# A change to a kernel

A Trainium2 kernel in raw Bass. Each change is traced through the code before it is run; then its result is given, and at the end why.

## The inputs

From the reference program:

~~~python
kernel_name = 'mk_cond_seq_d2_seqx_r4_4bc551'
~~~

The reference program's inputs, by name, type and shape:

~~~text
x: float32 [2, 1024, 288]
cond_1152: float32 [2, 288]
L0_cond_W_qkv: float32 [288, 864]
L0_cond_b_qkv: float32 [864]
L0_cond_W_proj: float32 [288, 288]
L0_cond_b_proj: float32 [288]
L0_cond_W_fc1: float32 [288, 1152]
L0_cond_b_fc1: float32 [1152]
L0_cond_W_fc2: float32 [1152, 288]
L0_cond_b_fc2: float32 [288]
L0_cond_W_ada: float32 [288, 1728]
L0_cond_b_ada: float32 [1728]
L1_cond_qkv_w: float32 [288, 864]
L1_cond_qkv_b: float32 [864]
L1_cond_proj_w: float32 [288, 288]
L1_cond_proj_b: float32 [288]
L1_cond_fc1_w: float32 [288, 1152]
L1_cond_fc1_b: float32 [1152]
L1_cond_fc2_w: float32 [1152, 288]
L1_cond_fc2_b: float32 [288]
L1_cond_ada_w: float32 [288, 1728]
L1_cond_ada_b: float32 [1728]
~~~

## The kernel

This version passes the check below. Parts that the changes do not touch are left out, as marked.

~~~python
from contextlib import ExitStack
import concourse.bass as bass
from concourse import mybir
F32 = mybir.dt.float32
F16 = mybir.dt.float16
BF16 = mybir.dt.bfloat16
ALU = mybir.AluOpType
ACT = mybir.ActivationFunctionType
AX = mybir.AxisListType
P = 128
B, L, C = 2, 1024, 288
H, D = 16, 18
FF = 4 * C
NT = B * L // P
TB = L // P
KB = 2
R = C - KB * P
EPS = 1e-6
HS, WS = 16.0, 64.0
UN = 1.0 / (HS * WS)
HG = 4
NG = B * H // HG
PARTS = 6
MR = 96
MROWS = 3 * HG
SK = PARTS * D + MROWS
# ... lines 27 to 29 left out
VW = 32
NW_QKV, NW_FC1, NW_FC2 = 3 * C, FF, C
def hidden_blocks_kernel(nc, x, cond, qkv_w, qkv_b, proj_w, proj_b, fc1_w, fc1_b, fc2_w, fc2_b,
                         ada_w, ada_b, identity, ones_rows, lo_rows, max_rows, zeros, out):
    gelus = [ACT.Gelu_apprx_tanh, ACT.Gelu]
    with ExitStack() as ctx:
        def sb(name, shape, dt=F32):
            return ctx.enter_context(nc.sbuf_tensor(name, shape, dt))
        def sem(name):
            return ctx.enter_context(nc.semaphore(name))
# ... lines 40 to 42 left out
        stacks = sb("stacks", [P, 2, 2, HG, L], BF16)
        stage = sb("stage", [P, 2, TB, HG, SK], BF16)
# ... lines 45 to 47 left out
        w_qkv = sb("w_qkv", [P, 5, NW_QKV], F16)
# ... lines 49 to 51 left out
        w_raw = sb("w_raw", [P, FF])
        w_mask = sb("w_mask", [P, FF], F16)
        ada = sb("ada", [P, B, 6, C])
# ... lines 55 to 76 left out
        cond_t = sb("cond_t", [96, 3 * B])
        silu_t = sb("silu_t", [96, 3 * B])
# ... lines 79 to 88 left out
        free2 = stacks[:].rearrange("p a m h n -> p (a m h n)")
# ... lines 90 to 92 left out
        ada_next = v_sb[:].rearrange("p t h d -> p (t h d)")[:, 0:B * 6 * C].rearrange(
            "p (b s n) -> p b s n", b=B, s=6)
        free3 = qk_sb[:].rearrange("p t n -> p (t n)")
        ada_w_sb = free3[0:96, 0:3 * 6 * C].rearrange("p (k n) -> p k n", k=3)
        ada_b_sb = free3[:, 3 * 6 * C:4 * 6 * C]
        cond_bc = free3[0:96, 4 * 6 * C:4 * 6 * C + 6 * P].rearrange("p (k n) -> p k n", n=P)
        bn_first = free3[:, 4 * 6 * C + 6 * P:4 * 6 * C + 6 * P + 6 * NT].rearrange("p (t n) -> p t n", n=6)
        ps = ctx.enter_context(nc.psum_tensor("ps", [P, 8, 512], F32))
        def bank(i):
            return ps[:, i, :]
# ... lines 103 to 108 stand in the diff
        free4 = stage[:].rearrange("p m t h s -> p (m t h s)").bitcast(F32)
        free5 = v_group[:].rearrange("p u k h d -> p (u k h d)")
        qk_prod = free2[:, 0:2 * D * H * H].bitcast(F32)
        qk_pair = free2[:, 2 * D * H * H:3 * D * H * H].bitcast(F32)
        ev_low = free4[:, 0:H // 2 * C]
        ev_high = [free4[:, H // 2 * C:H // 2 * C + H // 4 * C],
                   free5[:, 0:H // 4 * C]]
        head_s = free5[:, H // 4 * C:H // 4 * C + H * H].rearrange("p (h k) -> p h k", h=H)
        head_e = [o_cols[:, i, 0:H * H].rearrange("p (h k) -> p h k", h=H) for i in range(2)]
        head_max = o_cols[:, 0, H * H:H * H + H]
        head_sum = [o_cols[:, 0, H * H + H * (i + 1):H * H + H * (i + 2)] for i in range(2)]
        head_rec = [o_cols[:, 1, H * H + H * i:H * H + H * (i + 1)] for i in range(2)]
        turned_out = nc.dram_tensor("turned_out", (B, H, L, D), F32, kind="Internal").ap()
        qk_mult, qk_paired, qk_summed = sem("qk_mult"), sem("qk_paired"), sem("qk_summed")
        head_top, head_sub, head_exp = sem("head_top"), sem("head_sub"), sem("head_exp")
        head_total, head_inv = sem("head_total"), sem("head_inv")
# ... lines 125 to 131 stand in the diff
        stat_raw, stat_agg, stat_ready, rstd_ready = (sem("stat_raw"), sem("stat_agg"), sem("stat_ready"),
                                                      sem("rstd_ready"))
        xn_done = [sem(f"xn_done{i}") for i in range(3)]
        h_ready = [sem(f"h_ready{i}") for i in range(3)]
        hi_ready = [sem(f"hi_ready{i}") for i in range(3)]
        lo_ready = [sem(f"lo_ready{i}") for i in range(3)]
        turned = [sem(f"turned{i}") for i in range(3)]
# ... lines 139 to 145 stand in the diff
        scores_ready, probs_ready, pv_done = sem("scores_ready"), sem("probs_ready"), sem("pv_done")
        o_copied, o_turned, recip_done, o_ready = (sem("o_copied"), sem("o_turned"), sem("recip_done"),
                                                   sem("o_ready"))
        proj_mm, proj_y, x_mid = sem("proj_mm"), sem("proj_y"), sem("x_mid")
        fc1_mm, g_ready, g_hi, g_split = sem("fc1_mm"), sem("g_ready"), sem("g_hi"), sem("g_split")
        fc2_mm, fc2_y, fc2_g, x_new = sem("fc2_mm"), sem("fc2_y"), sem("fc2_g"), sem("x_new")
        out_done = sem("out_done")
        N_CONST = 8
        CONSTS = 16 * 4
        FULL, MIXED = 1, 6
        def weight_jobs(l):
            jobs = []
            for w, b, dst, n, done in ((qkv_w[l], qkv_b[l], w_qkv, NW_QKV, (qkv_mm, NT * l)),
                                       (proj_w[l], proj_b[l], w_proj, C, (proj_mm, NT * l)),
                                       (fc1_w[l], fc1_b[l], w_fc1, NW_FC1, (fc1_mm, 4 * FT * l))):
                for k in range(KB):
                    jobs.append(([(slice(0, P), w[k * P:(k + 1) * P, :])], n, dst[:, k, :], dst[:, KB + k, :], done))
                src = [(slice(R * i, R * i + R), w[KB * P:C, :]) for i in range(3)]
                src += [(slice(3 * R + i, 3 * R + i + 1), b.rearrange("(a n) -> a n", a=1)) for i in range(2)]
                src += [(slice(3 * R + 2, P), zeros[0:R - 2, 0:n])]
                jobs.append((src, n, dst[:, 4, :], None, done))
            fc2_v = fc2_w[l].rearrange("(f p) n -> p f n", p=P)
            for f0, f1 in ((0, 4), (4, 8), (8, 9)):
                n = (f1 - f0) * C
                jobs.append(([(slice(0, P), fc2_v[:, f0:f1, :])], n,
                             w_fc2[:, 0, f0:f1, :].rearrange("p f n -> p (f n)"),
                             w_fc2[:, 1, f0:f1, :].rearrange("p f n -> p (f n)"), (fc2_mm, NT * l)))
            return jobs
        JOBS = [weight_jobs(l) for l in range(2)]
        NJ = len(JOBS[0])
        QKV_JOBS, PROJ_JOBS, FC1_JOBS = 3, 6, 9
        ACT_JOBS = [(0, i) for i in range(QKV_JOBS)] + [(1, i) for i in range(QKV_JOBS, NJ)]
        LAG = 6
        FIRST, LAST = 8, NT
        PEELED = [n for n in range(NT + LAG + 1) if n < FIRST or n >= LAST]
        JOB_AT = {PEELED[i + 1]: QKV_JOBS + i for i in range(NJ - QKV_JOBS)}
# ... lines 182 to 187 stand in the diff
        def scaled(l, i):
            return sum(2 + (JOBS[a][b][3] is None) for a, b in ACT_JOBS[0:ACT_JOBS.index((l, i)) + 1])
        SLOTS = 2 * KT
        FIRST_SIDE, END_SIDE, M_SLOT = 1, SLOTS - 2, SLOTS - 2
        side = []
        for j in range(HG):
            for i in range(2 * TB):
                if i in (4, 8) and j + 1 < HG:
                    side.append(("T", i // 4 - 1, j + 1))
                side.append(("S", j, i // 2, i % 2))
        cut = [len(side) * n // (END_SIDE - FIRST_SIDE) for n in range(END_SIDE - FIRST_SIDE + 1)]
        def slot_side(n):
            if n == 0:
                return [("T", 0, 0), ("T", 1, 0)], [], []
            if n == M_SLOT:
                return [], [], [("M",)]
            if n > M_SLOT:
                return [], [], []
            steps = side[cut[n - FIRST_SIDE]:cut[n - FIRST_SIDE + 1]]
# ... lines 207 to 212 stand in the diff
        NT_STEPS = 2 * HG
        NS_STEPS = 2 * TB * HG
        O_SLOTS = (SLOTS // QC + 1, 1)
        block = ctx.enter_context(nc.Block())
        @block.sync
        def _(sp):
            def load_ada(l):
                if l:
                    sp.wait_ge(part_step, 2 * PSTEPS * NG * l)
# ... lines 222 to 246 stand in the diff
            load_weights(0, 0, 1)
            sp.dma_start(fc2_bias[:], fc2_b[0].rearrange("(a n) -> a n", a=1).to_broadcast([P, C])
                         ).then_inc(fc2_bias_in, 16)
            load_weights(0, 1, NJ)
            load_ada(1)
            load_weights(1, 0, QKV_JOBS)
            load_weights(1, QKV_JOBS, QKV_JOBS + 1)
            sp.wait_ge(fc2_y, NT)
            sp.dma_start(fc2_bias[:], fc2_b[1].rearrange("(a n) -> a n", a=1).to_broadcast([P, C])
                         ).then_inc(fc2_bias_in, 16)
            load_weights(1, QKV_JOBS + 1, NJ)
            for b in range(B):
                for t in range(TB):
                    sp.wait_ge(head_o, TB * b + t + 1)
                    sp.dma_start(turned_out[b, :, t * P:(t + 1) * P, :].rearrange("h p d -> p h d"),
                                 v_sb[:, TB * b + t, :, 0:D]).then_inc(o_stored, 16)
                sp.wait_ge(o_stored, 16 * TB * (b + 1))
                rows = turned_out[b].rearrange("h (a r) d -> (h a) (r d)", r=H).rearrange(
                    "(t p) (h d) -> p t h d", p=P, h=H)
                for t in range(TB):
                    sp.dma_start(v_sb[:, TB * b + t, :, 0:D], rows[:, t]).then_inc(o_loaded, 16)
            o_v = out.rearrange("b (t p) n -> p (b t) n", p=P)
            for c in range(4):
                sp.wait_ge(x_new, NT + 4 * c + 4)
                sp.dma_start(o_v[:, 4 * c:4 * c + 4, :], x_sb[:, 4 * c:4 * c + 4, :]).then_inc(out_done, 16)
            sp.wait_ge(out_done, 64)
        @block.gpsimd
        def _(pool):
            steps = [0]
            def chain(ins):
                steps[0] += 1
                ins.then_inc(w_step, 1)
                pool.wait_ge(w_step, steps[0])
            def split_weights(l, first, end):
                for i in range(first, end):
                    src, n, dst_hi, dst_lo, (done, count) = JOBS[l][i]
                    pool.wait_ge(w_in, loaded(l, i))
                    if l:
                        pool.wait_ge(done, count)
                    chain(nc.gpsimd.tensor_scalar(w_raw[:, 0:n], w_raw[:, 0:n], WS, None, ALU.mult))
                    chain(nc.gpsimd.tensor_copy(dst_hi, w_raw[:, 0:n]))
                    if dst_lo is None:
                        chain(nc.gpsimd.tensor_scalar(w_mask[:, 0:n], dst_hi, lo_row[:, 0:1], None, ALU.mult))
                        last = nc.gpsimd.tensor_tensor(dst_hi, w_raw[:, 0:n], w_mask[:, 0:n], ALU.subtract)
                    else:
                        last = nc.gpsimd.tensor_tensor(dst_lo, w_raw[:, 0:n], dst_hi, ALU.subtract)
                    last.then_inc(w_ready, 1)
            def finish_weights(l, i):
# ... lines 295 to 303 stand in the diff
                    t = s - 6
                    pool.wait_ge(ev_mult, t + 1)
                    for i in range(2):
                        low = ev_low[:, H // 4 * C * i:H // 4 * C * (i + 1)]
                        nc.gpsimd.tensor_tensor(low, low, ev_high[i], ALU.add).then_inc(ev_paired, 1)
                if not isinstance(s, int) or s < NT:
                    pool.wait_ge(hi_ready[0], NT + s + 1)
                    nc.gpsimd.tensor_tensor(hs[u][:, 1, :], hn[u], hs[u][:, 0, :], ALU.subtract
                                            ).then_inc(lo_ready[0], 1)
                if not isinstance(s, int) or 0 <= s - 3 < NT:
# ... lines 314 to 318 left out
                    nc.gpsimd.tensor_tensor(qk_pair, qk_prod[:, 0:half], qk_prod[:, half:2 * half], ALU.add
# ... lines 320 to 324 left out
            def cut_parts(src, m, order, n):
                st = stage[:, m].rearrange("p t h s -> p (t h) s")
                src4 = src.rearrange("p t (h d) -> p t h d", d=D)
# ... lines 328 to 331 left out
                first = [order.index(i) for i in (1, 2, 3)]
# ... lines 333 to 336 left out
                nc.gpsimd.tensor_tensor(rs4, src4, z4, ALU.add).then_inc(part_step, 1)
                pool.wait_ge(part_step, PSTEPS * n + 1)
                nc.gpsimd.tensor_tensor(at(first[0]), rs, z3, ALU.add).then_inc(part_step, 1)
                pool.wait_ge(part_step, PSTEPS * n + 2)
                nc.gpsimd.tensor_tensor(rs, rs, at(first[0]), ALU.subtract).then_inc(part_step, 1)
                pool.wait_ge(part_step, PSTEPS * n + 3)
                nc.gpsimd.tensor_tensor(at(first[1]), rs, z3, ALU.add).then_inc(part_step, 1)
                pool.wait_ge(part_step, PSTEPS * n + 4)
                last = nc.gpsimd.tensor_tensor(at(first[2]), rs, at(first[1]), ALU.subtract)
                for part in range(PARTS):
# ... lines 347 to 350 left out
                    for lo, hi in pieces:
                        zeros_in = zero_col[:].unsqueeze(1).to_broadcast([P, TB * HG, hi - lo])
                        last = nc.gpsimd.tensor_tensor(at(part, lo, hi), at(f, lo, hi), zeros_in, ALU.add)
                last.then_inc(part_step, 1)
            def add_projection(l, t):
                pool.wait_ge(proj_y, NT * l + t + 1)
                nc.gpsimd.tensor_tensor(x_sb[:, t, :], x_sb[:, t, :], y_sb[:, t % 2, :], ALU.add
# ... lines 358 to 360 left out
            def group_parts(l, p, u, first_round):
# ... lines 362 to 366 left out
                else:
                    pool.wait_ge(stack_turned, NT_STEPS * n)
                for m, order in ((0, (1, 1, 2, 1, 3, 2)), (1, (1, 2, 1, 3, 1, 2))):
                    cols = bass.ds(p * (HG * D) + (1 - m) * C, HG * D)
                    cut_parts(qk_sb[:, TB * u:TB * (u + 1), cols], m, order, 2 * n + m)
                if first_round:
                    pool.wait_ge(v_ready, NT * l + TB * (u + 1))
                else:
                    pool.wait_ge(pv_done, SLOTS * (n - 1))
                nc.gpsimd.tensor_tensor(v_group[:, u, :, :, 0:D + 1],
                                        v_sb[:, TB * u:TB * (u + 1), bass.ds(p * HG, HG), :],
                                        zero_col[:].unsqueeze(1).unsqueeze(1).to_broadcast([P, TB, HG, D + 1]),
                                        ALU.add).then_inc(vg_ready, 1)
            chain(nc.gpsimd.memset(power[:], -0.5))
            chain(nc.gpsimd.memset(zero_col[:], 0.0))
# ... lines 382 to 385 left out
            for i in range(QKV_JOBS):
                finish_weights(0, i)
            for l in range(2):
                if l == 0:
# ... lines 390 to 394 left out
                    split_weights(0, QKV_JOBS, NJ)
# ... lines 396 to 421 left out
                if l == 0:
                    split_weights(1, 0, QKV_JOBS)
                def add_mlp(t):
# ... lines 425 to 429 left out
                    nc.gpsimd.tensor_tensor(x_sb[:, t, :], x_sb[:, t, :], y_sb[:, t % 2, :],
                                            ALU.add).then_inc(x_new, 1)
# ... lines 432 to 439 left out
        def _(dve):
# ... lines 441 to 453 left out
            def statistics(t, n):
# ... lines 455 to 459 left out
                nc.vector.tensor_tensor(mean_var[:, t, :], mv[:, 0, :], eps_pair[:], ALU.add
                                        ).then_inc(stat_ready, 1)
            def normalise(ph, t, u, n, k, b, s):
                nc.vector.scalar_tensor_tensor(xn[u], x_sb[:, t, :], mean_var[:, t, 0:1], ada[:, b, s + 1, :],
                                               ALU.subtract, ALU.mult).then_inc(xn_done[ph], 1)
                dve.wait_ge(rstd_ready, k + 1)
                dve.wait_ge(xn_done[ph], n + 1)
                nc.vector.scalar_tensor_tensor(hn[u], xn[u], rstd[:, bass.ds(t, 1)], ada[:, b, s, :],
                                               ALU.mult, ALU.add).then_inc(h_ready[ph], 1)
            def low_part(ph, i, n):
                dve.wait_ge(hi_ready[ph], n + 1)
                nc.vector.tensor_tensor(hs4[i][:, 1, :], hn[i % 2], hs4[i][:, 0, :], ALU.subtract
                                        ).then_inc(lo_ready[ph], 1)
            def add_ada_bias(l):
                dst = ada_next if l else ada
                dve.wait_ge(ada_in, 32 * (l + 1))
                for i in range(4 * B):
                    b, q = divmod(i, 4)
# ... lines 478 to 484 stand in the diff
                if l:
                    dve.wait_ge(x_new, NT)
                dve.wait_ge(ada_sum, 4 * B * (l + 1))
                nc.vector.tensor_scalar(ada[:, :, 0:4:3, :], src[:, :, 0:4:3, :], HS, None, ALU.mult)
                last = nc.vector.tensor_scalar(ada[:, :, 1:5:3, :], src[:, :, 1:5:3, :], 1.0, HS,
                                               ALU.add, ALU.mult)
                if l:
                    last = nc.vector.tensor_copy(ada[:, :, 2:6:3, :], src[:, :, 2:6:3, :])
                last.then_inc(ada_ready, 1)
# ... lines 494 to 497 left out
            def reduce_scores(g, k, bk):
                j, i = divmod(k, 2 * TB)
                dve.wait_ge(max_mm, NS_STEPS * g + k + 1)
                nc.vector.reduce_max(row_max[:, j, i // 2, i % 2:i % 2 + 1], bank(bk), AX.X
                                     ).then_inc(max_done, 1)
            def split_maxima(g):
# ... lines 504 to 512 left out
                nc.vector.tensor_tensor(rest, neg, at[:, :, :, 0], ALU.subtract).then_inc(split_done, 1)
# ... lines 514 to 516 left out
                nc.vector.tensor_tensor(at[:, :, :, 2], rest, at[:, :, :, 1], ALU.subtract
                                        ).then_inc(parts_ready, 1)
            def place_maxima(g, par, bk):
                dve.wait_ge(max_turned, g + 1)
                for j in range(HG):
                    nc.vector.tensor_copy(stacks[MR:MR + MROWS, par, 1, j, :],
                                          bank16(bk, BF16)[MR:MR + MROWS, :]).then_inc(max_row, 1)
            def normalise_o(g, p, u, c, bk):
                o = bank(bk).rearrange("p (k d) -> p k d", d=VW)
                dve.wait_ge(o_turned, QC * g + c + 1)
                nc.vector.reciprocal(o_recip[:, c].unsqueeze(2), o[:, :, D:D + 1]).then_inc(recip_done, 1)
                dve.wait_ge(recip_done, QC * g + c + 1)
                t0, n = TB * u + TB // QC * c, TB // QC
                nc.vector.tensor_tensor(
                    v_sb[:, t0:t0 + n, bass.ds(p * HG, HG), 0:D],
                    o[:, :, 0:D].rearrange("p (t h) d -> p t h d", h=HG),
                    o_recip[:, c].rearrange("p (t h) -> p t h", h=HG).unsqueeze(3).to_broadcast([P, n, HG, D]),
# ... lines 534 to 544 stand in the diff
                        if done == NS_STEPS:
                            split_maxima(g)
                    elif step[0] == "M":
                        place_maxima(g, par, side_bank(bk))
                    bk += 1
                return bk, done
            def attention_half(l, p, u, bk, with_side, first):
                g, done = NG * l + 2 * p + u, 0
                for n in range(SLOTS):
                    if n == O_SLOTS[0]:
                        normalise_o(g, p, u, 0, side_bank(bk))
                        bk += 1
                    if n == O_SLOTS[1] and not first:
                        normalise_o(g - 1, p if u else p - 1, 1 - u, 1, side_bank(bk))
# ... lines 559 to 562 left out
            def attention():
                bk, done = 0, 0
                for n in range(SLOTS):
# ... lines 566 to 573 left out
                normalise_o(NG - 1, HG - 1, 1, 1, side_bank(bk))
            def take_projection(l, t, u, peeled):
# ... lines 576 to 579 left out
                nc.vector.scalar_tensor_tensor(y_sb[:, u, :], bank(2 + u)[:, 0:C], UN, ada[:, t // TB, 2, :],
                                               ALU.mult, ALU.mult).then_inc(proj_y, 1)
            def proj_low(l, t, u):
                dve.wait_ge(hi_ready[1], NT * l + t + 1)
                nc.vector.scalar_tensor_tensor(hs[u][:, 1, :].rearrange("p (h d) -> p h d", d=D),
                                               v_sb[:, t, :, 0:D], HS,
                                               hs[u][:, 0, :].rearrange("p (h d) -> p h d", d=D),
                                               ALU.mult, ALU.subtract).then_inc(lo_ready[1], 1)
            def proj_step(l, s, u):
# ... lines 589 to 602 left out
                if inside(5):
                    nc.vector.bn_aggr(mv[:, 0, :], bn[:, 0, :]).then_inc(stat_agg, 1)
                    dve.wait_ge(stat_agg, n + 1)
                    nc.vector.tensor_tensor(mean_var[:, s - 5, :], mv[:, 0, :], eps_pair[:], ALU.add
# ... lines 607 to 609 left out
            def mlp_chunk(l, c, last):
                for f in range(FT):
                    n = FT * (4 * l + c) + f
                    if not last and f % 2 == 0:
# ... lines 614 to 619 left out
                    nc.vector.scalar_tensor_tensor(gs[:, f, 1, :], g_sb[f % 2], HS, gs[:, f, 0, :],
                                                   ALU.mult, ALU.subtract).then_inc(g_split, 1)
                for i in range(4 + 2):
                    if i < 4:
# ... lines 624 to 627 left out
                        nc.vector.scalar_tensor_tensor(y_sb[:, i % 2, :], bank(4 + i % 2)[:, 0:C], UN,
                                                       fc2_bias[:], ALU.mult, ALU.add).then_inc(fc2_y, 1)
# ... lines 630 to 642 left out
            def subtract_maxima(t):
                sums = bank(6)[:, 0:H * H].rearrange("p (h k) -> p h k", h=H)
# ... lines 645 to 649 left out
                nc.vector.tensor_tensor(head_s, sums, head_max.unsqueeze(2).to_broadcast([P, H, H]),
                                        ALU.subtract).then_inc(head_sub, 1)
            def weigh_v(t, u):
# ... lines 653 to 655 left out
                nc.vector.tensor_reduce(head_sum[u], head_e[u], AX.X, ALU.add).then_inc(head_total, 1)
                def part(dst, k0, k1):
                    n = k1 - k0
                    return nc.vector.tensor_tensor(
                        dst.rearrange("p (k h d) -> p k h d", k=n, h=H),
# ... lines 661 to 671 left out
            def normalise_heads(t, u):
                dve.wait_ge(head_inv, t + 1)
                dve.wait_ge(ev_summed, t + 1)
                nc.vector.tensor_tensor(v_sb[:, t, :, 0:D], bank(7)[:, 0:C].rearrange("p (h d) -> p h d", d=D),
# ... lines 676 to 684 left out
                    multiply_qk(s - 3)
                if inside(4):
                    subtract_maxima(s - 4)
                if inside(5):
                    weigh_v(s - 5, 1 - u)
                if inside(6):
                    normalise_heads(s - 6, u)
            def spread_cond():
                nc.vector.tensor_copy(cond_bc, silu_t[:].unsqueeze(2).to_broadcast([96, 3 * B, P])
# ... lines 694 to 700 stand in the diff
            for t in range(NT):
                nc.vector.bn_aggr(mean_var[:, t, :], bn_first[:, t, :]).then_inc(stat_agg, 1)
            dve.wait_ge(stat_agg, NT)
            nc.vector.tensor_scalar(mean_var[:, :, 1:2], mean_var[:, :, 1:2], EPS, None, ALU.add
                                    ).then_inc(stat_ready, NT)
            add_ada_bias(0)
            for l in range(2):
                scale_ada(l)
                if l == 0:
# ... lines 710 to 741 left out
                        i = (0, 1, None, 2, 3)[t - NT]
                        mlp_normalise(l, i, i)
                dve.wait_ge(fc2_bias_in, 16 * (l + 1))
                low_part(2, 3, NT * l + 3)
                mlp_chunk(l, 0, False)
                if l == 0:
                    add_ada_bias(1)
                with dve.Fori(1, 3) as c:
                    mlp_chunk(l, c, False)
# ... lines 751 to 757 stand in the diff
                src, n, dst_hi, dst_lo, (done, count) = JOBS[l][i]
                def chain(ins):
                    steps[0] += 1
                    ins.then_inc(w_scaled, 1)
                    act.wait_ge(w_scaled, steps[0])
# ... lines 763 to 770 stand in the diff
                def inside(lag):
                    return not isinstance(s, int) or 0 <= s - lag < NT
                if inside(0):
                    high_part(0, u, NT + s, 2)
                if inside(2):
                    take_qkv(1, s - 2, u)
                if inside(0):
                    take_hT(0, u, NT + s, hT[u])
                if inside(4):
# ... lines 780 to 786 left out
            for i in range(QKV_JOBS):
                scale_weights(0, i)
            def high_part(ph, i, n, gap):
# ... lines 790 to 792 left out
                nc.scalar.activation(hs4[i][:, 0, :], hn[i % 2], ACT.Copy).then_inc(hi_ready[ph], 1)
            def take_hT(ph, u, n, dst):
                act.wait_ge(turned[ph], n + 1)
                nc.scalar.activation(dst, bank16(u, F16)[:, 0:5 * P].rearrange("p (k n) -> p k n", k=5),
                                     ACT.Copy).then_inc(hT_ready[ph], 1)
            def take_qkv(l, t, u):
                act.wait_ge(qkv_mm, NT * l + t + 1)
                nc.scalar.activation(qk_sb[:, t, 0:C], bank(2 + 2 * u)[:, 0:C], ACT.Copy, scale=UN * D ** -0.5)
                k = ps[:, 2 + 2 * u:4 + 2 * u, :].rearrange("p b n -> p (b n)")[:, C:C + 2 * (512 - C)]
                nc.scalar.activation(qk_sb[:, t, C:2 * C].rearrange("p (x n) -> p x n", x=2),
                                     k.rearrange("p (x n) -> p x n", x=2)[:, :, 0:C // 2], ACT.Copy, scale=UN
                                     ).then_inc(qk_ready, 1)
                nc.scalar.activation(v_sb[:, t, :, 0:D], bank(3 + 2 * u)[:, C // 2:HALF].rearrange(
                    "p (h d) -> p h d", d=D), ACT.Copy, scale=UN).then_inc(v_ready, 1)
            def qkv_tile(l, t, u, peeled):
                high_part(0, u, NT * l + t, 0 if peeled and l == 0 else 2)
                if not peeled:
                    take_qkv(l, t - 2, u)
                take_hT(0, u, NT * l + t, hT[u])
# ... lines 812 to 822 stand in the diff
                return bk, k
            def exponents(g, n, first, u_first, after_first):
                s = SLOTS * g + n
                if not first:
                    act.wait_ge(pv_done, s - 1)
                for pair in range(2):
                    if pair and n == KT:
                        copy_o(g, 0, u_first)
                    if pair and n == 0 and not u_first:
# ... lines 832 to 837 left out
            def copy_o(g, c, first):
                act.wait_ge(pv_done, SLOTS * g + KT * (c + 1))
                if not first:
                    act.wait_ge(o_turned, QC * (g - 1) + c + 1)
                nc.scalar.activation(o_cols[:, c, :], bank(6), ACT.Copy).then_inc(o_copied, 1)
            def attention_half(l, p, u, bk, with_side, first):
                g, k = NG * l + 2 * p + u, 0
                for n in range(SLOTS):
# ... lines 846 to 851 left out
            def attention():
                bk, k = 0, 0
                for n in range(SLOTS):
# ... lines 855 to 863 left out
            def proj_step(l, s, u):
                if not isinstance(s, int) or s < NT:
                    if not isinstance(s, int) or l or s > 1:
                        act.wait_ge(turned[1], NT * l + s - 1)
                    nc.scalar.activation(hs[u][:, 0, :].rearrange("p (h d) -> p h d", d=D), v_sb[:, s, :, 0:D],
                                         ACT.Copy, scale=HS).then_inc(hi_ready[1], 1)
                if not isinstance(s, int) or s:
                    take_hT(1, 1 - u, NT * l + s - 1, hT[1 - u])
            def mlp_chunk(l, c, last):
                t1 = 4 * (c + 1)
                for f in range(FT):
# ... lines 875 to 878 left out
                    nc.scalar.activation(g_sb[f % 2], bank(2 + f % 2), gelus[l], scale=UN).then_inc(g_ready, 1)
# ... lines 880 to 882 left out
                    nc.scalar.activation(gs[:, f, 0, :], g_sb[f % 2], ACT.Copy, scale=HS).then_inc(g_hi, 1)
                    if not last and f % 2 == 1:
                        high_part(2, f // 2, NT * l + t1 + f // 2, 4)
                if not last:
# ... lines 887 to 932 left out
        def _(pe):
            def turn(ph, u, n, first, parts=None, banks=2):
# ... lines 935 to 937 left out
                at = bank16(u, F16)
# ... lines 939 to 943 left out
                for i, part in enumerate((both[:, 0, KB * P:C], both[:, 1, KB * P:C], both[:, 0, KB * P:C],
                                          ones_blk[:])):
                    mm = nc.tensor.transpose(at[R * i:R * (i + 1), 4 * P:5 * P], part, ident16[:])
                mm.then_inc(turned[ph], 1)
            PRODUCTS = [(0, 0), (2, 0), (0, 2), (1, 1), (3, 1), (1, 3), (4, 4)]
            def qkv_mms(l, t, u, first):
# ... lines 950 to 953 left out
                for i, (a, w) in enumerate(PRODUCTS):
                    for o in range(2):
                        mm = nc.tensor.matmul(bank(2 + 2 * u + o)[:, 0:HALF], hT[u][:, a, :],
                                              w_qkv[:, w, o * HALF:(o + 1) * HALF],
                                              start=(i == 0), stop=(i == len(PRODUCTS) - 1))
                mm.then_inc(qkv_mm, 1)
            def head_step(s, u):
# ... lines 961 to 964 left out
                if inside(6):
# ... lines 966 to 968 left out
                    for k in range(H // 2):
                        if k % (H // 4) == 0:
                            pe.wait_ge(ev_paired, 2 * t + 1 + k // (H // 4))
                        mm = nc.tensor.matmul(bank(7)[:, 0:C], ident[:], ev_low[:, k * C:(k + 1) * C],
                                              start=(k == 0), stop=(k == H // 2 - 1))
                    mm.then_inc(ev_summed, 1)
                if inside(0):
                    turn(0, u, NT + s, isinstance(s, int) and s < 2)
                if inside(3):
                    t = s - 3
                    if not isinstance(s, int) or t:
                        pe.wait_ge(head_sub, t)
                    pe.wait_ge(qk_paired, t + 1)
                    for d in range(D // 2):
# ... lines 983 to 988 stand in the diff
                if step[0] == "T":
                    _, m, j = step
                    k = count["T"]
                    if k == 0:
                        pe.wait_ge(part_step, 2 * PSTEPS * (g + 1))
                    for t in range(TB):
                        mm = nc.tensor.transpose(bank16(bk, BF16)[0:SK, t * P:(t + 1) * P],
# ... lines 996 to 1012 stand in the diff
                    count["S"] += 1
                    return max_done, NS_STEPS * g + k + 1
                pe.wait_ge(parts_ready, g + 1)
                for t in range(TB):
                    mm = nc.tensor.transpose(bank16(bk, BF16)[MR:MR + MROWS, t * P:(t + 1) * P],
                                             max_parts[:, t, :], identb[:])
                mm.then_inc(max_turned, 1)
                return max_row, HG * (g + 1)
            def scores(g, u, n, pair, first):
                c, kt = divmod(n, KT)
                s = SLOTS * g + n
# ... lines 1024 to 1027 left out
                for j in (2 * pair, 2 * pair + 1):
                    mm = nc.tensor.matmul(bank(2 + j), stacks[0:SK, u, 0, j, kt * P:(kt + 1) * P],
                                          stacks[0:SK, u, 1, j, c * 512:(c + 1) * 512], start=True, stop=True)
                mm.then_inc(scores_ready, 1)
            def weigh(g, u, n, first):
                c, kt = divmod(n, KT)
                pe.wait_ge(probs_ready, 2 * (SLOTS * g + n) + 2)
# ... lines 1035 to 1038 left out
                for j in range(HG):
                    mm = nc.tensor.matmul(bank(6)[VW * j:VW * (j + 1), :], v_group[:, u, kt, j, :],
                                          probs[:, n % 2, j, :], start=(kt == 0), stop=(kt == KT - 1))
                mm.then_inc(pv_done, 1)
            def turn_o(g, c, bk, freed):
# ... lines 1044 to 1046 left out
                for q in range(TB // QC):
                    mm = nc.tensor.transpose(bank(bk)[:, q * P:(q + 1) * P], o_cols[:, c, q * P:(q + 1) * P],
                                             ident[:])
                mm.then_inc(o_turned, 1)
                return o_ready, QC * g + c + 1
            def attention_half(l, p, u, bk, recent, with_side, last, first):
                g, count = NG * l + 2 * p + u, {"T": 0, "S": 0}
                def side(steps, bk):
                    for step in steps:
                        freed = side_step(g + 1, 1 - u, step, count, side_bank(bk), recent.pop(0))
# ... lines 1057 to 1059 left out
                for n in range(SLOTS):
                    before, between, after = slot_side(n) if with_side else ([], [], [])
                    if n == O_SLOTS[0]:
                        recent.append(turn_o(g, 0, side_bank(bk), recent.pop(0)))
                        bk += 1
                    if n == O_SLOTS[1] and not first:
                        recent.append(turn_o(g - 1, 1, side_bank(bk), recent.pop(0)))
                        bk += 1
                    bk = side(before, bk)
                    if n < SLOTS - 1:
# ... lines 1070 to 1074 left out
                    else:
                        if not last:
                            scores(g + 1, 1 - u, 0, 0, False)
                        weigh(g, u, n, first)
                        if not last:
                            scores(g + 1, 1 - u, 0, 1, False)
                return bk
            def attention():
                bk, count = 0, {"T": 0, "S": 0}
                recent = [(hT_ready[0], NT - 1), (hT_ready[0], NT), (ada_sum, 4 * B)]
                for n in range(SLOTS):
                    for step in steps_of(n):
                        recent.append(side_step(0, 0, step, count, side_bank(bk), recent.pop(0)))
# ... lines 1088 to 1103 left out
                turn_o(NG - 1, 1, side_bank(bk), recent.pop(0))
            def proj_mms(l, t, u, first):
# ... lines 1106 to 1109 left out
                for i, (a, w) in enumerate(PRODUCTS):
                    mm = nc.tensor.matmul(bank(2 + u)[:, 0:C], hT[u][:, a, :], w_proj[:, w, :],
                                          start=(i == 0), stop=(i == len(PRODUCTS) - 1))
                mm.then_inc(proj_mm, 1)
            def proj_step(l, s, u):
                if not isinstance(s, int) or s > 1:
                    proj_mms(l, s - 2, u, isinstance(s, int) and s < 4)
                turn(1, u, NT * l + s, isinstance(s, int) and s < 2)
            def mlp_chunk(l, c, last):
                pe.wait_ge(hT_ready[2], NT * l + 4 * (c + 1))
                for f in range(FT):
# ... lines 1121 to 1123 left out
                    for i, (a, w) in enumerate(PRODUCTS):
                        mm = nc.tensor.matmul(bank(2 + f % 2), w_fc1[:, w, f * P:(f + 1) * P], h2T[:, a, :],
                                              start=(i == 0), stop=(i == len(PRODUCTS) - 1))
                    mm.then_inc(fc1_mm, 1)
                if not last:
                    for i in range(4):
                        turn(2, MLP_BANKS[i], NT * l + 4 * (c + 1) + i, False, hs4[i], 4)
                pe.wait_ge(g_split, FT * (4 * l + c + 1))
                for i in range(4):
# ... lines 1133 to 1135 left out
                    for f in range(FT):
                        for a, w in ((0, 0), (1, 0), (0, 1)):
                            mm = nc.tensor.matmul(bank(4 + i % 2)[:, 0:C], gs[:, f, a, i * P:(i + 1) * P],
                                                  w_fc2[:, w, f, :], start=(f == 0 and (a, w) == (0, 0)),
                                                  stop=(f == FT - 1 and (a, w) == (0, 1)))
                    mm.then_inc(fc2_mm, 1)
            def conditioning(l):
                pe.wait_ge(cond_ready, l + 1)
                pe.wait_ge(ada_in, 32 * (l + 1))
                if l:
# ... lines 1146 to 1155 stand in the diff
            pe.wait_ge(const_ready, 1)
            conditioning(0)
            for l in range(2):
# ... lines 1159 to 1164 stand in the diff
                    qkv_mms(l, 0, 0, True)
                    turn(0, 0, 2, False)
                    qkv_mms(l, 1, 1, True)
                    turn(0, 1, 3, False)
                    with pe.Fori(2, TB) as i:
                        for u in range(2):
                            qkv_mms(l, 2 * i + u - 2, u, False)
                            turn(0, u, 2 * i + u, False)
                    for u in range(2):
                        qkv_mms(l, NT - 2 + u, u, False)
                    attention()
                else:
                    pe.wait_ge(w_ready, NJ + QKV_JOBS)
# ... lines 1178 to 1182 left out
                    for s in range(LAST, NT + LAG + 1):
                        head_step(s, s % 2)
                        for n in early_proj(s):
                            if n == 0:
                                pe.wait_ge(w_ready, NJ + PROJ_JOBS)
# ... lines 1188 to 1198 left out
                for i in range(4):
                    turn(2, MLP_BANKS[i], NT * l + i, l == 0, hs4[i], 4)
                pe.wait_ge(w_ready, NJ * (l + 1))
                mlp_chunk(l, 0, False)
                if l == 0:
                    conditioning(1)
                    pe.wait_ge(ada_sum, 4 * B * 2)
# ... lines 1206 to 1213 left out
def kernel(**inputs):
# ... lines 1215 to 1238 left out
    out = nc.dram_tensor("out_0", (B, L, C), F32, kind="ExternalOutput").ap()
# ... lines 1240 to 1242 left out
~~~

## The check

Each version is built for the chip and then run in the instruction-level simulator with its race detector on. The run must end, and the outputs must be finite and agree with the reference within bounds. A version can fail by a data race, a semaphore race, a deadlock, NaN or inf, wrong values, a read of memory that it has not written, or a refusal by the build. The simulator fills memory that was never written with NaN and refuses most reads of bytes that still belong to an earlier tile.

## Change 1, to the kernel above

~~~diff
--- before.py
+++ after.py
@@ -103,6 +103,8 @@
         HALF = 3 * C // 2
         def bank16(i, dt):
             return ps[:, i, :].bitcast(dt)
+        def ada_bank(l, i):
+            return 6 + i % 2 if l else i
         MLP_BANKS = (0, 1, 6, 7)
         def side_bank(i):
             return (0, 1, 7)[i % 3]
@@ -125,7 +127,7 @@
         ev_mult, ev_paired, ev_summed, head_o = sem("ev_mult"), sem("ev_paired"), sem("ev_summed"), sem("head_o")
         o_stored, o_loaded = sem("o_stored"), sem("o_loaded")
         const_in, const_ready = sem("const_in"), sem("const_ready")
-        x_in, ada_in, fc2_bias_in = sem("x_in"), sem("ada_in"), sem("fc2_bias_in")
+        x_in, cond_in, ada_in, fc2_bias_in = sem("x_in"), sem("cond_in"), sem("ada_in"), sem("fc2_bias_in")
         w_in, w_ready, w_step, w_scaled = sem("w_in"), sem("w_ready"), sem("w_step"), sem("w_scaled")
         silu_ready, cond_ready = sem("silu_ready"), sem("cond_ready")
         ada_mm, ada_sum, ada_ready = sem("ada_mm"), sem("ada_sum"), sem("ada_ready")
@@ -139,7 +141,7 @@
         hT_ready = [sem(f"hT_ready{i}") for i in range(3)]
         qkv_mm, qk_ready, v_ready = sem("qkv_mm"), sem("qk_ready"), sem("v_ready")
         part_step, vg_ready = sem("part_step"), sem("vg_ready")
-        stack_turned, stack_ready, stack_first = sem("stack_turned"), sem("stack_ready"), sem("stack_first")
+        stack_turned, stack_by_act, stack_by_dve = sem("stack_turned"), sem("stack_by_act"), sem("stack_by_dve")
         max_mm, max_done, neg_done, split_done = (sem("max_mm"), sem("max_done"), sem("neg_done"),
                                                   sem("split_done"))
         parts_ready, max_turned, max_row = sem("parts_ready"), sem("max_turned"), sem("max_row")
@@ -182,6 +184,10 @@
         def early_proj(s):
             first = NT + 2
             return (2 * (s - first), 2 * (s - first) + 1) if first <= s < first + TB // 2 else ()
+        def raw(l, i):
+            if (l, i) in ACT_JOBS[1:QKV_JOBS]:
+                return stacks[:].rearrange("p a m h n -> p (a m h n)").bitcast(F32)[:, NW_QKV * (i - 1):NW_QKV * i]
+            return w_raw[:, 0:JOBS[l][i][1]]
         def loaded(l, i):
             jobs = (JOBS[0] + JOBS[1])[0:NJ * l + i + 1]
             return 16 * sum(len(job[0]) for job in jobs)
@@ -207,6 +213,8 @@
             between, after = (len(steps) + 1) // 4, len(steps) // 2
             before = len(steps) - between - after
             return steps[:before], steps[before:before + between], steps[before + between:]
+        BY_DVE = [(0, 0), (1, 0), (0, 1), (1, 1)]
+        TURNS = [step[1:] for n in range(SLOTS) for step in sum(slot_side(n), []) if step[0] == "T"]
         def steps_of(n):
             return sum(slot_side(n), [])
         PSTEPS = 5
@@ -222,25 +230,24 @@
                 sp.dma_start(ada_w_sb, ada_w[l].rearrange("(k p) n -> p k n", p=96)).then_inc(ada_in, 16)
                 sp.dma_start(ada_b_sb, ada_b[l].rearrange("(a n) -> a n", a=1).to_broadcast([P, 6 * C])
                              ).then_inc(ada_in, 16)
+            with nc.allow_non_contiguous_dma(reason="576 numbers"):
+                for b in range(B):
+                    sp.dma_start(cond_t[:].rearrange("p (k b) -> p k b", b=B)[:, :, b],
+                                 cond[b].rearrange("(k p) -> p k", p=96)).then_inc(cond_in, 16)
             sp.dma_start(ident[:], identity).then_inc(const_in, 16)
             sp.dma_start(ones_raw[:], ones_rows).then_inc(const_in, 16)
             sp.dma_start(max_raw[:], max_rows).then_inc(const_in, 16)
             sp.dma_start(lo_row[:], lo_rows).then_inc(const_in, 16)
-            with nc.allow_non_contiguous_dma(reason="576 numbers"):
-                for b in range(B):
-                    sp.dma_start(cond_t[:].rearrange("p (k b) -> p k b", b=B)[:, :, b],
-                                 cond[b].rearrange("(k p) -> p k", p=96)).then_inc(x_in, 16)
             load_ada(0)
             x_v = x.rearrange("b (t p) n -> p (b t) n", p=P)
             for q in range(4):
                 sp.dma_start(x_sb[:, 4 * q:4 * q + 4, :], x_v[:, 4 * q:4 * q + 4, :]).then_inc(x_in, 16)
             def load_weights(l, lo, hi):
                 for i in range(lo, hi):
-                    if NJ * l + i:
+                    if NJ * l + i >= QKV_JOBS:
                         sp.wait_ge(w_ready, NJ * l + i)
                     for rows, src in JOBS[l][i][0]:
-                        n = JOBS[l][i][1]
-                        dst = w_raw[rows, 0:n]
+                        dst = raw(l, i)[rows, :]
                         if len(src.shape) == 3:
                             dst = dst.rearrange("p (f n) -> p f n", n=C)
                         sp.dma_start(dst, src).then_inc(w_in, 16)
@@ -295,9 +302,9 @@
                 _, n, dst_hi, dst_lo, _ = JOBS[l][i]
                 pool.wait_ge(w_scaled, scaled(l, i))
                 if dst_lo is None:
-                    last = nc.gpsimd.tensor_tensor(dst_hi, w_raw[:, 0:n], w_mask[:, 0:n], ALU.subtract)
+                    last = nc.gpsimd.tensor_tensor(dst_hi, raw(l, i), w_mask[:, 0:n], ALU.subtract)
                 else:
-                    last = nc.gpsimd.tensor_tensor(dst_lo, w_raw[:, 0:n], dst_hi, ALU.subtract)
+                    last = nc.gpsimd.tensor_tensor(dst_lo, raw(l, i), dst_hi, ALU.subtract)
                 last.then_inc(w_ready, 1)
             def head_step(s, u):
                 if not isinstance(s, int) or 0 <= s - 6 < NT:
@@ -478,7 +485,7 @@
                     cols = slice(q * 6 * C // 4, (q + 1) * 6 * C // 4)
                     dve.wait_ge(ada_mm, 4 * B * l + i + 1)
                     nc.vector.tensor_tensor(dst[:, b].rearrange("p s n -> p (s n)")[:, cols],
-                                            bank(6 + i % 2)[:, 0:6 * C // 4], ada_b_sb[:, cols], ALU.add
+                                            bank(ada_bank(l, i))[:, 0:6 * C // 4], ada_b_sb[:, cols], ALU.add
                                             ).then_inc(ada_sum, 1)
             def scale_ada(l):
                 src = ada_next if l else ada
@@ -534,11 +541,11 @@
                     ALU.mult).then_inc(o_ready, 1)
             def side_slot(g, par, n, bk, done):
                 for step in steps_of(n):
-                    if step[0] == "T" and step[2] == 0:
-                        k = NT_STEPS * g + step[1] + 1
-                        dve.wait_ge(stack_turned, k)
-                        nc.vector.tensor_copy(stacks[0:SK, par, step[1], 0, :], bank16(side_bank(bk), BF16)[0:SK, :]
-                                              ).then_inc(stack_first, 1)
+                    if step[0] == "T" and step[1:] in BY_DVE:
+                        _, m, j = step
+                        dve.wait_ge(stack_turned, NT_STEPS * g + TURNS.index((m, j)) + 1)
+                        nc.vector.tensor_copy(stacks[0:SK, par, m, j, :], bank16(side_bank(bk), BF16)[0:SK, :]
+                                              ).then_inc(stack_by_dve, 1)
                     elif step[0] == "S":
                         reduce_scores(g, done, side_bank(bk))
                         done += 1
@@ -694,7 +701,7 @@
                                       ).then_inc(cond_ready, 1)
             dve.wait_ge(silu_ready, 1)
             spread_cond()
-            dve.wait_ge(x_in, 16 * 6)
+            dve.wait_ge(x_in, 16 * 4)
             for t in range(NT):
                 nc.vector.bn_stats(bn_first[:, t, :], x_sb[:, t, :]).then_inc(stat_raw, 1)
             dve.wait_ge(stat_raw, NT)
@@ -751,7 +758,7 @@
                 mlp_chunk(l, 3, True)
         @block.scalar
         def _(act):
-            act.wait_ge(x_in, 16 * 6)
+            act.wait_ge(cond_in, 16 * B)
             nc.scalar.activation(silu_t[:], cond_t[:], ACT.Silu).then_inc(silu_ready, 1)
             steps = [0]
             def scale_weights(l, i):
@@ -763,8 +770,8 @@
                 act.wait_ge(w_in, loaded(l, i))
                 if l:
                     act.wait_ge(done, count)
-                chain(nc.scalar.activation(w_raw[:, 0:n], w_raw[:, 0:n], ACT.Copy, scale=WS))
-                chain(nc.scalar.activation(dst_hi, w_raw[:, 0:n], ACT.Copy))
+                chain(nc.scalar.activation(raw(l, i), raw(l, i), ACT.Copy, scale=WS))
+                chain(nc.scalar.activation(dst_hi, raw(l, i), ACT.Copy))
                 if dst_lo is None:
                     chain(nc.scalar.activation(w_mask[:, 0:n], dst_hi, ACT.Copy, scale=lo_row[:, 0:1]))
             def head_step(s, u):
@@ -812,11 +819,11 @@
             def take_stack(g, par, step, k, bk):
                 act.wait_ge(stack_turned, NT_STEPS * g + k + 1)
                 nc.scalar.activation(stacks[0:SK, par, step[1], step[2], :], bank16(bk, BF16)[0:SK, :],
-                                     ACT.Copy).then_inc(stack_ready, 1)
+                                     ACT.Copy).then_inc(stack_by_act, 1)
             def side_slot(g, par, n, bk, k):
                 for step in steps_of(n):
                     if step[0] == "T":
-                        if step[2]:
+                        if step[1:] not in BY_DVE:
                             take_stack(g, par, step, k, side_bank(bk))
                         k += 1
                     bk += 1
@@ -983,6 +990,9 @@
                         mm = nc.tensor.matmul(bank(6)[:, 0:H * H], ident[:], qk_pair[:, d * H * H:(d + 1) * H * H],
                                               start=(d == 0), stop=(d == D // 2 - 1))
                     mm.then_inc(qk_summed, 1)
+            def stack_taken(g, m, j):
+                mine = [turn for turn in TURNS if (turn in BY_DVE) == ((m, j) in BY_DVE)]
+                return (stack_by_dve if (m, j) in BY_DVE else stack_by_act), len(mine) * g + mine.index((m, j)) + 1
             def side_step(g, par, step, count, bk, freed):
                 sem_freed, value = freed
                 pe.wait_ge(sem_freed, value)
@@ -996,17 +1006,13 @@
                                                  stage[:, m, t, j, :], identb[:])
                     mm.then_inc(stack_turned, 1)
                     count["T"] += 1
-                    if j == 0:
-                        return stack_first, 2 * g + m + 1
-                    return stack_ready, (NT_STEPS - 2) * g + k - 1
+                    return stack_taken(g, m, j)
                 if step[0] == "S":
                     _, j, t, half = step
                     k = count["S"]
                     if k % (2 * TB) == 0:
-                        if j == 0:
-                            pe.wait_ge(stack_first, 2 * (g + 1))
-                        else:
-                            pe.wait_ge(stack_ready, (NT_STEPS - 2) * g + 2 * j)
+                        for m in range(2):
+                            pe.wait_ge(*stack_taken(g, m, j))
                     nc.tensor.matmul(bank(bk), stacks[0:SK, par, 1, j, t * P:(t + 1) * P],
                                      stacks[0:SK, par, 0, j, half * 512:(half + 1) * 512],
                                      start=True, stop=True).then_inc(max_mm, 1)
@@ -1146,10 +1152,10 @@
                     pe.wait_ge(hT_ready[2], 8)
                 for i in range(4 * B):
                     b, q = divmod(i, 4)
-                    if i > 1:
+                    if l and i > 1:
                         pe.wait_ge(ada_sum, 4 * B * l + i - 1)
                     for k in range(3):
-                        mm = nc.tensor.matmul(bank(6 + i % 2)[:, 0:6 * C // 4], cond_bc[:, k * B + b, :],
+                        mm = nc.tensor.matmul(bank(ada_bank(l, i))[:, 0:6 * C // 4], cond_bc[:, k * B + b, :],
                                               ada_w_sb[:, k, q * 6 * C // 4:(q + 1) * 6 * C // 4],
                                               start=(k == 0), stop=(k == 2))
                     mm.then_inc(ada_mm, 1)
@@ -1159,6 +1165,7 @@
                 if l:
                     pe.wait_ge(fc2_y, NT * l)
                 if l == 0:
+                    pe.wait_ge(ada_sum, 4 * B)
                     turn(0, 0, 0, True)
                     turn(0, 1, 1, True)
                     pe.wait_ge(w_ready, QKV_JOBS)
~~~

### Trace

**Step 1. The diff, hunk by hunk.**
- `ada_bank(l, i)`: bank `i` for layer 0, `6 + i % 2` for layer 1.
- New semaphore `cond_in`.
- `stack_ready` and `stack_first` become `stack_by_act` and `stack_by_dve`.
- `raw(l, i)`: a view of `stacks` for jobs (0,1) and (0,2), otherwise `w_raw`.
- `BY_DVE` and `TURNS` tables.
- sp: the cond loads move first and increment `cond_in`. `load_weights` waits only from job 3 on, and its destination is `raw`.
- pool: `finish_weights` reads `raw`.
- dve: `add_ada_bias` uses `ada_bank`. `side_slot` takes four turned stacks. `x_in` is waited to 64.
- act: waits `cond_in`. Scaling works on `raw`. `take_stack` skips `BY_DVE`.
- pe: `stack_taken`, with waits to match. `conditioning(0)` has no inner `ada_sum` wait. `ada_sum >= 8` stands before the first turn.

**Step 2. Conditioning banks.** For l = 0, i runs 0 to 7 and `ada_bank(0, i)` gives banks 0 to 7, so each matmul group has a bank of its own. Each output is 6*288/4 = 432 fp32, inside 512. DVE waits `ada_mm >= i + 1` before it reads bank i, while PE has moved on to bank i+1, so no bank is shared. Bank 0 is next written by `turn(0, 0, 0, True)`, and `pe.wait_ge(ada_sum, 4 * B)` holds that until all eight reads end. For l = 1 the banks are 6 and 7, and `if l and i > 1` keeps the old wait, at 8 + i - 1.

**Step 3. Turn order.** Slot 0 gives (0,0), (1,0). Then each j below 3 adds (0,j+1) at i = 4 and (1,j+1) at i = 8. `TURNS` is therefore (0,0), (1,0), (0,1), (1,1), (0,2), (1,2), (0,3), (1,3). DVE waits `stack_turned >= 8g + index + 1`, that is 8g+1 to 8g+4. ACT's k counts every T, so its first wait is 8g + 5. The value returned for (1,1) is `stack_by_dve`, 4g + 4; for (0,2) it is `stack_by_act`, 4g + 1. Both match the increments per group. At g = 0, j = 1, the first S waits for 3 and 4. At g = 1, j = 3, it waits for 4 + 3 and 4 + 4 on ACT.

**Step 4. Can the DVE copy overwrite a stack that scores still read?** The other parity's scores precede the new transposes in PE's program. The Trainium skill's page on TensorE says matmuls start and complete in program order, so `stack_turned` also covers the older reads. Both queues take T and S in slot order, so no cycle appears. `place_maxima` writes rows 96 to 107 after `max_turned`, which follows every S and with it the stack copies. That part is ordered.

**Step 5. Extent of `raw`.** `stacks` holds 2*2*4*1024 = 16384 bf16, or 8192 fp32 per partition. Jobs 1 and 2 take columns 0:864 and 864:1728. Job 2's six DMAs cover rows 0:96, 96, 97 and 98:128, so all 128 rows are written. The first stack copy comes after PE's `w_ready >= QKV_JOBS`, hence after pool's last read. Lines 90 to 92, which may name other views of `stacks`, are left out.

**Step 6. x and cond.** `cond_in` receives two increments of 16 and ACT waits 32, the full total. `x_in` receives four and DVE waits 64, also the full total. Neither wait can be met by a partial set.

**Step 7. What does `w_in` count now?** Before, `if NJ * l + i:` made job 1 wait `w_ready >= 1`, which pool raises only after ACT has seen job 0's load. One job was in flight at a time. Now jobs 0, 1 and 2 pass `if NJ * l + i >= QKV_JOBS:` without a wait. SP issues job 0 (one DMA), the bias load, job 1 (one DMA) and job 2 (six DMAs), with nothing between them. All eight weight DMAs increment the same semaphore through `sp.dma_start(dst, src).then_inc(w_in, 16)`.

ACT executes `act.wait_ge(w_in, loaded(l, i))`. For (0,0) the value is 16, for (0,1) it is 32, for (0,2) it is 128. Only the last equals everything in flight. The value 16 can be made of engine completions from job 0 together with job 1 or job 2. ACT then scales `w_raw[:, 0:864]` while part of job 0 is still landing.

**Step 8. Does the SP queue restore the order?** The skill's DMA page says completion is not FIFO per issuing engine. It names this very case: two DMAs in flight sharing one semaphore, where the wait can pass before the earlier has landed. No other wait stands between ACT and job 0's load: the preceding one is `cond_in`. The suspicion holds for the waits at 16 and at 32. Job 3 is not affected, since SP waits `w_ready >= 3` before it.

**Step 9. What else hung on the removed wait?** Job 2 has `dst_lo` None, so ACT reads `lo_row[:, 0:1]` as scale. For this job `scale_weights` waits only on `w_in` (and on its own chain), not on `const_in`. Earlier a path could run through `w_ready` from pool, whose lines 382 to 385 are left out. Now job 2's load is issued without that path, and the printed lines show no wait of ACT on `const_in` before this read. Lines 780 to 786 before ACT's call are left out and could hold a wait. This is a possible data race, reached after the wait at 16.

**Step 10. Weighing.** Banks, turn counts, extents and the new `cond_in` hold. The fault met first is ACT's wait for `w_in` at 16, which increments of three unordered jobs can meet; it is present on every schedule. The `lo_row` read comes later and rests on unseen lines. If the race detector took DMAs of one queue to complete in order, both would vanish and the version would probably pass. The forecast is a semaphore race on `w_in`.

Verdict before the run: it fails with a semaphore race (chance of passing: 27 in 100).

### Result

The version failed with a semaphore race.

~~~text
SemaphoreRace: Activation (I-3883) waits for semaphore $120 w_in >= 16, which can be met by SP (I-64) (incremented it to 16) and also by SP (I-72) (incremented it to 128): on hardware the wait may pass after either.
~~~

## Trying a fix

Step 7 found this: the message's 16 is job 0's `loaded(0, 0)`, its 128 job 2's completed total on `w_in`. Jobs in flight together that are each waited for by themselves need separate semaphores; restoring SP's waits would undo the overlap. Step 9's `lo_row` read likely lost its order too and needs `const_in`.

~~~diff
--- before.py
+++ after.py
@@ -130,4 +130,5 @@
         x_in, cond_in, ada_in, fc2_bias_in = sem("x_in"), sem("cond_in"), sem("ada_in"), sem("fc2_bias_in")
         w_in, w_ready, w_step, w_scaled = sem("w_in"), sem("w_ready"), sem("w_step"), sem("w_scaled")
+        w_first = [sem(f"w_first{i}") for i in range(3)]
         silu_ready, cond_ready = sem("silu_ready"), sem("cond_ready")
         ada_mm, ada_sum, ada_ready = sem("ada_mm"), sem("ada_sum"), sem("ada_ready")
@@ -189,6 +190,9 @@
                 return stacks[:].rearrange("p a m h n -> p (a m h n)").bitcast(F32)[:, NW_QKV * (i - 1):NW_QKV * i]
             return w_raw[:, 0:JOBS[l][i][1]]
+        def load_sem(l, i):
+            return w_first[i] if NJ * l + i < QKV_JOBS else w_in
         def loaded(l, i):
-            jobs = (JOBS[0] + JOBS[1])[0:NJ * l + i + 1]
+            n = NJ * l + i
+            jobs = (JOBS[0] + JOBS[1])[n if n < QKV_JOBS else QKV_JOBS:n + 1]
             return 16 * sum(len(job[0]) for job in jobs)
         def scaled(l, i):
@@ -251,5 +255,5 @@
                         if len(src.shape) == 3:
                             dst = dst.rearrange("p (f n) -> p f n", n=C)
-                        sp.dma_start(dst, src).then_inc(w_in, 16)
+                        sp.dma_start(dst, src).then_inc(load_sem(l, i), 16)
             load_weights(0, 0, 1)
             sp.dma_start(fc2_bias[:], fc2_b[0].rearrange("(a n) -> a n", a=1).to_broadcast([P, C])
@@ -768,5 +772,5 @@
                     ins.then_inc(w_scaled, 1)
                     act.wait_ge(w_scaled, steps[0])
-                act.wait_ge(w_in, loaded(l, i))
+                act.wait_ge(load_sem(l, i), loaded(l, i))
                 if l:
                     act.wait_ge(done, count)
@@ -791,4 +795,5 @@
                     nc.scalar.activation(head_e[u].rearrange("p h k -> p (h k)"),
                                          head_s.rearrange("p h k -> p (h k)"), ACT.Exp).then_inc(head_exp, 1)
+            act.wait_ge(const_in, CONSTS)
             act.wait_ge(const_in, CONSTS)
             for i in range(QKV_JOBS):
~~~

The first three jobs now raise semaphores of their own, with full totals 16, 16 and 96, so no other load can meet a wait. `w_in` counts from job 3, where SP's `w_ready` wait leaves one job in flight. `const_in` reaches 64 by four loads, so the added wait ends. Three more semaphores must fit, and left-out views of `stacks` could still clash with `raw`; a pass is the likelier outcome. Chance of passing: 83 in 100.

The patched version passed the check.

The pass confirms that a semaphore for each early job removes the reported race; the patched version was not run on a chip. This cures the fault and keeps the three jobs in flight together. The added `const_in` wait was a guess at left-out lines, and it orders nothing new. The unmarked line below it in the patch shows that the same wait already stood before `for i in range(QKV_JOBS):`. So it is not true that the `lo_row` read likely lost its order and needs `const_in`.

## Why change 1 failed

The rule is in the Trainium skill's DMA page: when DMAs in flight share a semaphore, a wait for less than their full total can pass early, because one's engine completions can fill the other's count. Before the change, `if NJ * l + i:` held job 1 until `w_ready` reached 1. By the skill page, a chip could scale a job 0 tile that had only partly landed (not run).

The trace in hindsight. The forecast was right. Steps 7 and 8 decided it. Step 7 holds, and so does step 8's conclusion. Its clause that the preceding wait is `cond_in` is false: the unmarked line in the patch shows a wait on `const_in` between the two, in lines left out of the print. That wait does not count job 0's load, so the race remains.

Step 9 rested on left-out lines, and its possible race on `lo_row` does not exist. The wait that it allowed for in lines 780 to 786 is there: `act.wait_ge(const_in, CONSTS)` asks for the full total of the four constant loads, `lo_row` among them, before ACT's first job. The message also ends step 10's doubt whether the checker takes DMAs of one queue to complete in order: it does not. The bank, turn and extent checks of steps 2 to 6 are in accord with the pass.

To carry over. When a change removes a wait that kept DMA loads one at a time, list every DMA now in flight on the shared semaphore. A wait that counts only some of them is safe only if each increment it leaves out is ordered after the wait, or after the increments that it counts. Otherwise wait for the full total, or give each group of loads that is waited for by itself a semaphore of its own.
